# A change to a kernel

A Trainium2 kernel in raw Bass. Each change is traced through the code before it is run; then its result is given, and at the end why.

## The inputs

From the reference program:

~~~python
kernel_name = 'mk_seq_preln_d2_jaxref_r4_9a7f6c'
~~~

The reference program's inputs, by name, type and shape:

~~~text
L0_attn_hidden_states: float32 [2, 2048, 256]
L0_attn_Wq: float32 [256, 256]
L0_attn_bq: float32 [256]
L0_attn_Wk: float32 [256, 256]
L0_attn_bk: float32 [256]
L0_attn_Wv: float32 [256, 256]
L0_attn_bv: float32 [256]
L0_attn_Wo: float32 [256, 256]
L0_attn_bo: float32 [256]
L0_attn_rel_bias: float32 [32, 16]
L0_ffn_gate_w: float32 [8, 256]
L0_ffn_lb_bias: float32 [8]
L0_ffn_w1: float32 [8, 256, 256]
L0_ffn_w2: float32 [8, 256, 256]
L0_ffn_cfc: float32 [256, 256]
L0_ffn_cproj: float32 [256, 256]
L1_attn_Wq: float32 [256, 256]
L1_attn_Wk: float32 [64, 256]
L1_attn_Wv: float32 [64, 256]
L1_attn_Wo: float32 [256, 256]
L1_attn_q_gain: float32 [16]
L1_attn_pair_mix: float32 [8, 2, 2]
L1_ffn_w_gate: float32 [704, 256]
L1_ffn_w_up: float32 [704, 256]
L1_ffn_w_down: float32 [256, 704]
~~~

## The kernel

This version passes the check below. Parts that the changes do not touch are left out, as marked.

~~~python
from contextlib import ExitStack
import numpy as np
import concourse.bass as bass
from concourse import mybir
ALU = mybir.AluOpType
ACT = mybir.ActivationFunctionType
AX = mybir.AxisListType
F32 = mybir.dt.float32
BF16 = mybir.dt.bfloat16
I32 = mybir.dt.int32
U32 = mybir.dt.uint32
P = 128
# ... lines 13 to 15 left out
TPC = CH // P
# ... lines 17 to 30 left out
START = 1
# ... lines 32 to 44 left out
        self.eng, self.sem, self.per, self.base, self.n = eng, sem, per, done * per, 0
# ... lines 46 to 55 left out
class Norm:
# ... lines 57 to 77 left out
    def normalise(self, dve, c, st, x, s_xhat_free, n_free):
# ... lines 79 to 82 left out
        for t in range(TPC):
            dve.tensor_scalar(self.xhat[:, t], x[:, t], self.mv[:, t, 0:1], self.rstd[:, t:t + 1],
                              ALU.subtract, ALU.mult).then_inc(self.s_xhat, 1)
# ... lines 86 to 95 left out
def phase_qkv(nc, k, X_d, Wq, bq, Wk, bk, Wv, bv, rel_bias):
    with ExitStack() as ctx:
# ... lines 98 to 100 left out
        sem = lambda name: new_semaphore(nc, ctx, sems, name)
# ... lines 102 to 174 left out
        def _(pool):
# ... lines 176 to 178 left out
            for b in range(B):
                for cls in range(2):
                    pool.dma_start(k.LS[b * NH:(b + 1) * NH, cls],
                                   line[:, cls * D:(cls + 1) * D].unsqueeze(1).to_broadcast([NH, P, D])).then_inc(s_lstored, 16)
                pool.dma_start(k.BC[b * NG:(b + 1) * NG].rearrange("g c j -> (g c j)").unsqueeze(0),
# ... lines 184 to 186 left out
        def _(dve):
            dve.wait_ge(s_w, START + 16 * NLOAD)
            dve.tensor_scalar(bqs[:, :], bqk[:, 0], HD ** -0.5, None, ALU.mult).then_inc(s_bqs, 1)
# ... lines 190 to 195 left out
            dve.tensor_scalar(far[:, :, :, :], far[:, :, :, :], BIAS_GAIN, None, ALU.mult).then_inc(s_far, 1)
# ... lines 197 to 292 left out
def phase_attention(nc, k, Wgu, Wd):
# ... lines 294 to 315 left out
    with ExitStack() as ctx:
# ... lines 317 to 319 left out
        sem = lambda name: new_semaphore(nc, ctx, sems, name)
# ... lines 321 to 432 left out
        def _(pool):
            for par in range(2):
                pool.memset(kk[KR:KR + NPART, par].rearrange("r j t -> r (j t)"), 1.0).then_inc(s_ones, 1)
            def body(par, pair, more, more2):
                g = pair * 2 + par
                pool.wait_ge(s_kv[par], START + (pair + 1) * 16 * (2 + HG))
                for n, (qc, kt, pi) in enumerate(tiles):
                    if n in banded:
# ... lines 441 to 443 left out
                        pool.tensor_tensor(tile, tile, ee[:, par, 2 * pi:2 * pi + 2, e:e + hi - lo], ALU.mult).then_inc(s_band, 1)
# ... lines 445 to 462 left out
        def _(dve):
# ... lines 464 to 468 left out
            def shifts(par, g):
# ... lines 470 to 475 left out
                for side in range(2):
                    st.mark(dve.tensor_tensor(sh[:, :, side].rearrange("p c (j q) -> p c j q", j=HG),
                                              far[:, side].unsqueeze(1).unsqueeze(3).to_broadcast([P, CPB, HG, TPC]), m, ALU.subtract))
# ... lines 479 to 596 left out
def phase_experts(nc, k, X_in, X_out, Wo, bo, gate, lb, w1, w2):
# ... lines 598 to 602 left out
    with ExitStack() as ctx:
# ... lines 604 to 606 left out
        sem = lambda name: new_semaphore(nc, ctx, sems, name)
# ... lines 608 to 684 left out
        def _(pool):
            def add_bias(par, pair):
                pool.wait_ge(s_ld[par], START + (pair + 1) * 32)
                pool.tensor_tensor(x_sb[:, par], x_sb[:, par], bo_sb[:, :].unsqueeze(1).to_broadcast([P, TPC, D]), ALU.add).then_inc(s_bias, 1)
            def body(par, pair, more):
                c = pair * 2 + par
                for e in range(NX):
                    for m in range(KH):
                        pool.wait_ge(s_relu, START + c * NH2 + KH * e + m + 1)
                        pool.wait_ge(s_out, START + c * NOUT + max(e - 1, 0) * TPC)
                        pool.tensor_tensor(hh[:, e % 2, m], rl[:, m], rl[:, m], ALU.mult).then_inc(s_sq, 1)
# ... lines 696 to 734 left out
        def _(dve):
# ... lines 736 to 738 left out
            def attention_out(n, st):
                for t in range(TPC):
# ... lines 741 to 744 left out
                    dve.tensor_tensor(att[:, t].rearrange("p (h e) -> p h e", e=HD), heads[:, :, 0:HD],
                                      rec[:, t].unsqueeze(2).to_broadcast([P, NH, HD]), ALU.mult).then_inc(s_att, 1)
# ... lines 747 to 758 left out
            def gates(par, n, st):
# ... lines 760 to 762 left out
                st.mark(dve.tensor_tensor(z[:, :, :], lg[:, :, :], lb_sb[:, :].unsqueeze(1).to_broadcast([P, TPC, NE]), ALU.add))
# ... lines 764 to 772 left out
                for i in range(TOPK):
                    st.mark(dve.tensor_tensor(oh[:, i], iota[:, :].unsqueeze(1).to_broadcast([P, TPC, NE]),
                                              idf[:, :, i:i + 1].to_broadcast([P, TPC, NE]), ALU.is_equal))
# ... lines 776 to 779 left out
                st.mark(dve.tensor_tensor(ws[:, :, :], sg[:, :, :], mask[:, :, :], ALU.mult))
# ... lines 781 to 787 left out
                dve.tensor_tensor(we[:, par], ws[:, :, :], tot[:, 2].unsqueeze(2).to_broadcast([P, TPC, NE]), ALU.mult).then_inc(s_we, 1)
                st.end()
            def accumulate(par, c, e):
                for t in range(TPC):
                    dve.wait_ge(s_out, START + c * NOUT + e * TPC + t + 1)
                    if e < NE:
                        ins = dve.scalar_tensor_tensor(out=x_sb[:, par, t], in0=ps_o[:, t % 2, 0:D], scalar=we[:, par, t, e:e + 1],
                                                       in1=x_sb[:, par, t], op0=ALU.mult, op1=ALU.add)
# ... lines 796 to 887 left out
                        if e == 1:
                            turn_sums(1 - par, pair + par, c + 1)
                        if e == 2:
                            turn_att(c + 1)
                        if e == 3:
                            project(c + 1)
                        if e == 5:
                            transpose_tiles(pe, c + 1, norm, ps_t, ident, s_at1, c + 2, s_tp)
                        if e == 6:
                            gate_scores(1 - par, c + 1)
            pe.wait_ge(s_w, START + 16 * 6)
            turn_sums(0, 0, 0)
            turn_att(0)
            project(0)
            transpose_tiles(pe, 0, norm, ps_t, ident, s_at1, 1, s_tp)
            gate_scores(0, 0)
            pe.wait_ge(s_wx, START + 32)
            pairs(pe, body)
def phase_local(nc, k, X_in, X_out, Wq, Wk, Wv, Wo, gain, mix):
    NQ, NKV = 16, 4
    REP = NQ // NKV
    NHD = NQ + NKV
    QKV = (NHD + NKV) * HD
    W = 64
    PAD = 32
    RMS_EPS = 1e-6
    SAFE = 60.0
    with ExitStack() as ctx:
        sb = lambda name, shape, dt=F32: ctx.enter_context(nc.sbuf_tensor(name, shape, dt))
        psum = lambda name, shape: ctx.enter_context(nc.psum_tensor(name, shape, F32))
        sems = []
        sem = lambda name: new_semaphore(nc, ctx, sems, name)
        ident = sb("d_ident", [P, P])
        w_sb = sb("d_w", [P, KD, QKV])
        wo = sb("d_wo", [P, KD, D])
        gain_sb = sb("d_gain", [P, NQ])
        g20 = sb("d_scale", [P, NHD])
        shf = sb("d_shift", [P, 3, NQ])
        mix_sb = sb("d_mix", [P, NQ // 2, 2, 2])
        maskd = sb("d_mask", [P, P])
        maskp = sb("d_mask_prev", [P, W])
        x_sb = sb("d_x", [P, 2, TPC, D])
        x_add = sb("d_x_add", [P, TPC, D])
        tab = sb("d_tab", [P, 2, TPC, 2 * HD])
        pm = sb("d_mask_first", [P, 2, W])
        norm = Norm(nc, ctx, sems, "d")
        xT = sb("d_xT", [P, KD, CH])
        qk = sb("d_qk", [P, TPC, NHD * HD])
        sq = sb("d_sq", [P, TPC, NHD * HD])
        ss = sb("d_ss", [P, 5, TPC, NHD])
        nrm = sb("d_nrm", [P, TPC, NHD * HD])
        t1 = sb("d_t1", [P, TPC, NHD * HD])
        t2 = sb("d_t2", [P, TPC, NHD * HD])
        qp = sb("d_qp", [P, TPC, REP, NKV, PAD])
        kp = sb("d_kp", [P, TPC, NKV, PAD])
        qT = sb("d_qT", [P, 2, TPC, REP * P])
        kz = sb("d_kz", [P, 2, NKV, TPC + 1, P])
        vn = sb("d_vn", [P, 2, TPC + 1, NKV, VW])
        pd = sb("d_pd", [P, 2, 2, 2, REP * P])
        pq = sb("d_pq", [P, 2, 2, 2, REP * W])
        yT = sb("d_yT", [P, REP * P])
        small = sb("d_small_pool", [1, 2])
        rec = sb("d_rec", [P, TPC, REP * NKV])
        yn = sb("d_yn", [P, TPC, D])
        ma = sb("d_mix_a", [P, TPC, D])
        mb = sb("d_mix_b", [P, TPC, D])
        zz = sb("d_z", [P, TPC, D])
        zT = sb("d_zT", [P, KD, CH])
        ps_a = psum("d_ps_a", [P, 2, CH])
        ps_b = psum("d_ps_b", [P, 2, CH])
        ps_d = psum("d_ps_d", [P, 2, CH])
        ps_p = psum("d_ps_p", [P, CH])
        ps_y = psum("d_ps_y", [P, CH])
        s_w, s_set, s_pre = sem("d_w_loaded"), sem("d_set"), sem("d_prepared")
        s_ld, s_st = [sem("d_ld0"), sem("d_ld1")], sem("d_stored")
        s_res = sem("d_x_add_loaded")
        s_dve, s_pool = sem("d_dve_steps"), sem("d_pool_steps")
        s_tp, s_xT0, s_xT1 = sem("d_transposed"), sem("d_xT0_ready"), sem("d_xT1_ready")
        s_proj, s_qkv, s_sq, s_ms, s_rt, s_rr = sem("d_projected"), sem("d_qkv_ready"), sem("d_squares"), sem("d_mean_square"), sem("d_root"), sem("d_scales_ready")
        s_nrm, s_rope, s_qt, s_qT, s_kt = sem("d_normed"), sem("d_rotated"), sem("d_q_turned"), sem("d_qT_ready"), sem("d_k_turned")
# ... lines 968 to 973 stand in the diff
        block = ctx.enter_context(nc.Block())
        NW = 9
        @block.sync
        def _(sp):
            def load(par, pair):
                c = pair * 2 + par
                sp.dma_start(x_sb[:, par], X_in[bass.ds(c * CH, CH), :].rearrange("(t p) d -> p t d", p=P)).then_inc(s_ld[par], 16)
            def load_tables(par, pair):
                c = pair * 2 + par
                sp.dma_start(tab[:, par].rearrange("p t n -> p (t n)"), k.rope_d[bass.ds(c % CPB, 1)].squeeze(0)).then_inc(s_ld[par], 16)
                sp.dma_start(pm[:, par], k.first_d[bass.ds(c % CPB, 1)].squeeze(0)).then_inc(s_ld[par], 16)
            def body(par, pair, more):
                c = pair * 2 + par
                if not isinstance(pair, int):
# ... lines 988 to 994 stand in the diff
                sp.wait_ge(s_add, START + (c + 1) * TPC)
                sp.dma_start(X_out[bass.ds(c * CH, CH), :].rearrange("(t p) d -> p t d", p=P), x_add[:, :, :]).then_inc(s_st, 16)
            sp.dma_start(ident[:, :], k.ident_d).then_inc(s_w, 16)
            load(0, 0)
            load_tables(0, 0)
            load(1, 0)
            load_tables(1, 0)
            at = 0
            for w in (Wq, Wk, Wv):
                n = w.shape[1]
                sp.dma_start(w_sb[:, :, at:at + n], w.rearrange("(k p) m -> p k m", p=P)).then_inc(s_w, 16)
                at += n
            sp.dma_start(wo[:, :, :], Wo.rearrange("(k p) m -> p k m", p=P)).then_inc(s_w, 16)
            sp.dma_start(gain_sb[:, :], gain.partition_broadcast(P)).then_inc(s_w, 16)
            sp.dma_start(mix_sb[:, :, :, :].rearrange("p a b c -> p (a b c)"), mix.rearrange("a b c -> (a b c)").partition_broadcast(P)).then_inc(s_w, 16)
            sp.dma_start(maskd[:, :], k.mask_d).then_inc(s_w, 16)
            sp.dma_start(maskp[:, :], k.first_d[1]).then_inc(s_w, 16)
            pairs(sp, body)
            sp.wait_ge(s_st, START + 16 * NC)
        @block.gpsimd
        def _(pool):
            pool.memset(kz[:, :, :, :, :].rearrange("p a g t n -> p (a g t n)"), 0.0).then_inc(s_set, 1)
            pool.memset(vn[:, :, :, :, :].rearrange("p a t g n -> p (a t g n)"), 1.0).then_inc(s_set, 1)
            pool.memset(qp[:, :, :, :, :].rearrange("p t j g n -> p (t j g n)"), 0.0).then_inc(s_set, 1)
            pool.memset(kp[:, :, :, :].rearrange("p t g n -> p (t g n)"), 0.0).then_inc(s_set, 1)
            pool.memset(small[:, :], 0.0).then_inc(s_set, 1)
            pool.wait_ge(s_set, START + 5)
            pool.memset(kp[:, :, :, HD:HD + 1].rearrange("p t g n -> p (t g) n"), 1.0).then_inc(s_set, 1)
            pool.wait_ge(s_w, START + 16 * NW)
            def previous(par, n):
                pool.wait_ge(s_kT0, START + n * 2)
                pool.wait_ge(s_kT1, START + n * 2)
                pool.wait_ge(s_qkv, START + n * TPC)
                pool.tensor_tensor(small[:, 1:2], small[:, 0:1], small[:, 0:1], ALU.add)
                pool.tensor_copy(kz[:, par, :, 0], kz[:, 1 - par, :, TPC])
                pool.tensor_copy(vn[:, par, 0], vn[:, 1 - par, TPC]).then_inc(s_slot, 1)
            def squares(n):
                pool.wait_ge(s_qkv, START + n * TPC + TPC)
                pool.tensor_tensor(sq[:, :, :], qk[:, :, :], qk[:, :, :], ALU.mult).then_inc(s_sq, 1)
            def scale(n):
                pool.wait_ge(s_rr, START + n + 1)
                pool.wait_ge(s_rope, START + n)
                pool.tensor_tensor(nrm[:, :, :].rearrange("p t (h e) -> p (t h) e", e=HD), qk[:, :, :].rearrange("p t (h e) -> p (t h) e", e=HD),
                                   ss[:, 4].rearrange("p t h -> p (t h)").unsqueeze(2).to_broadcast([P, TPC * NHD, HD]), ALU.mult).then_inc(s_nrm, 1)
            def mask_prev(par, c, t, u):
                pool.wait_ge(s_ep, START + c * 8 + 2 * t + u + 1)
                m = pm[:, par] if t == 0 else maskp[:, :]
                tile = pq[:, t % 2, u].rearrange("p g (j q) -> p (g j) q", q=W)
                pool.tensor_tensor(tile, tile, m.unsqueeze(1).to_broadcast([P, 2 * REP, W]), ALU.mult).then_inc(s_mp, 1)
            def mix_pairs(c):
                st = Steps(pool, s_pool, 2, c)
                pool.wait_ge(s_yn, START + (c + 1) * TPC)
                for i, out in enumerate((ma, mb)):
                    for t in range(TPC):
                        y = yn[:, t].rearrange("p (a i e) -> p a i e", i=2, e=HD)[:, :, i]
                        ins = pool.tensor_tensor(out[:, t].rearrange("p (a o e) -> p a o e", o=2, e=HD), y.unsqueeze(2).to_broadcast([P, NQ // 2, 2, HD]),
                                                 mix_sb[:, :, :, i].unsqueeze(3).to_broadcast([P, NQ // 2, 2, HD]), ALU.mult)
                    st.mark(ins)
                st.wait()
                st.end()
                pool.wait_ge(s_zt, START + c)
                pool.tensor_tensor(zz[:, :, :], ma[:, :, :], mb[:, :, :], ALU.add).then_inc(s_z, 1)
            def body(par, pair, more):
                c = pair * 2 + par
                mask_prev(par, c, 2, 0)
                if more:
# ... lines 1061 to 1067 stand in the diff
                mix_pairs(c)
                if more:
                    for t in range(2):
                        for u in range(2):
                            mask_prev(1 - par, c + 1, t, u)
            squares(0)
            scale(0)
            pool.wait_ge(s_qkv, START + TPC)
            pool.memset(vn[:, 0, 0].rearrange("p g n -> p (g n)"), 1.0).then_inc(s_slot, 1)
            for t in range(2):
                for u in range(2):
                    mask_prev(0, 0, t, u)
            pairs(pool, body)
        @block.scalar
        def _(act):
            def copy_x(n):
                act.wait_ge(s_tp, START + n + 1)
                act.activation(xT[:, 0], ps_a[:, 0], ACT.Copy).then_inc(s_xT0, 1)
            def copy_qkv(par, n):
                act.wait_ge(s_nrm, START + n)
                for t in range(TPC):
                    act.wait_ge(s_proj, START + n * TPC + t + 1)
                    act.activation(vn[:, par, t + 1, :, 0:HD], ps_a[:, t % 2, NHD * HD:QKV].rearrange("p (g e) -> p g e", e=HD), ACT.Copy)
                    act.activation(qk[:, t], ps_a[:, t % 2, 0:NHD * HD], ACT.Copy).then_inc(s_qkv, 1)
            def root(n):
                act.wait_ge(s_ms, START + n + 1)
                act.activation(ss[:, 2], ss[:, 1], ACT.Sqrt).then_inc(s_rt, 1)
            def copy_q(par, n):
                for t in range(TPC):
                    act.wait_ge(s_qt, START + n * TPC + t + 1)
                    act.activation(qT[:, par, t], ps_a[:, t % 2], ACT.Copy).then_inc(s_qT, 1)
            def copy_k(par, n):
                act.wait_ge(s_kt, START + n + 1)
                for g in range(0, 2):
                    act.activation(kz[PAD * g:PAD * g + PAD, par, g, 1:TPC + 1], ps_a[PAD * g:PAD * g + PAD, 0].rearrange("p (t n) -> p t n", n=P),
                                   ACT.Copy).then_inc(s_kT0, 1)
            def exps(c, t, u):
                i = c * 8 + 2 * t + u
                act.wait_ge(s_d, START + i + 1)
                act.wait_ge(s_pv, START + c * TPC + max(t - 1, 0))
                act.activation(pd[:, t % 2, u], ps_d[:, :, :], ACT.Exp).then_inc(s_ed, 1)
                act.wait_ge(s_p, START + i + 1)
                act.activation(pq[:, t % 2, u].rearrange("p g n -> p (g n)"), ps_p[:, :], ACT.Exp).then_inc(s_ep, 1)
            def copy_y(c, t):
                act.wait_ge(s_pv, START + c * TPC + t + 1)
                act.wait_ge(s_yt, START + c * TPC + t)
                act.activation(yT[:, :], ps_y[:, :], ACT.Copy).then_inc(s_y, 1)
            def copy_z(c):
                act.wait_ge(s_zt, START + c + 1)
                act.activation(zT[:, 0], ps_b[:, 0], ACT.Copy).then_inc(s_zT0, 1)
            def body(par, pair, more):
                c = pair * 2 + par
                if more:
                    norm.on_scalar(act, c + 1)
                copy_y(c, 0)
                exps(c, 2, 0)
                if more:
                    copy_x(c + 1)
                    copy_qkv(1 - par, c + 1)
                exps(c, 2, 1)
                copy_y(c, 1)
                exps(c, 3, 0)
                if more:
                    root(c + 1)
                exps(c, 3, 1)
                copy_y(c, 2)
                copy_y(c, 3)
                if more:
                    copy_q(1 - par, c + 1)
                    copy_k(1 - par, c + 1)
                    exps(c + 1, 0, 0)
                    exps(c + 1, 0, 1)
                    exps(c + 1, 1, 0)
                copy_z(c)
                if more:
                    exps(c + 1, 1, 1)
            act.wait_ge(s_set, START + 6)
            norm.on_scalar(act, 0)
            copy_x(0)
            copy_qkv(0, 0)
            root(0)
            copy_q(0, 0)
            copy_k(0, 0)
            for t in range(2):
                for u in range(2):
                    exps(0, t, u)
            pairs(act, body)
        @block.vector
        def _(dve):
            RMS, ROT = 2, 3
            def steps(n):
                return Steps(dve, s_dve, Norm.STEPS + RMS + ROT, n)
            def copy_x(n):
                dve.wait_ge(s_tp, START + n + 1)
                dve.tensor_copy(xT[:, 1], ps_a[:, 1]).then_inc(s_xT1, 1)
            def mean_squares(n, st):
                dve.wait_ge(s_sq, START + n + 1)
                st.mark(dve.tensor_reduce(ss[:, 0], sq[:, :, :].rearrange("p t (h e) -> p t h e", e=HD), AX.X, ALU.add))
                st.wait()
                dve.tensor_scalar(ss[:, 1], ss[:, 0], 1.0 / HD, RMS_EPS, ALU.mult, ALU.add).then_inc(s_ms, 1)
            def scales(n, st):
                dve.wait_ge(s_rt, START + n + 1)
                st.mark(dve.reciprocal(ss[:, 3], ss[:, 2]))
                st.wait()
                dve.wait_ge(s_nrm, START + n)
                dve.tensor_tensor(ss[:, 4], ss[:, 3], g20[:, :].unsqueeze(1).to_broadcast([P, TPC, NHD]), ALU.mult).then_inc(s_rr, 1)
            def rotate(par, n, st):
                dve.wait_ge(s_nrm, START + n + 1)
                v = lambda a: a[:, :, :].rearrange("p t (h e) -> p t h e", e=HD)
                cs = lambda lo, hi: tab[:, par, :, lo:hi].unsqueeze(2).to_broadcast([P, TPC, NHD, hi - lo])
                half = HD // 2
                st.mark(dve.tensor_tensor(v(t1), v(nrm), cs(0, HD), ALU.mult))
                st.mark(dve.tensor_tensor(v(t2)[:, :, :, 0:half], v(nrm)[:, :, :, half:HD], cs(HD, HD + half), ALU.mult))
                st.mark(dve.tensor_tensor(v(t2)[:, :, :, half:HD], v(nrm)[:, :, :, 0:half], cs(HD + half, 2 * HD), ALU.mult))
                st.wait()
                dve.wait_ge(s_kt, START + n)
                for t in range(TPC):
                    dve.tensor_tensor(qp[:, t, :, :, 0:HD].rearrange("p j g e -> p g j e"), t1[:, t, 0:NQ * HD].rearrange("p (g j e) -> p g j e", g=NKV, e=HD),
                                      t2[:, t, 0:NQ * HD].rearrange("p (g j e) -> p g j e", g=NKV, e=HD), ALU.add)
                dve.tensor_tensor(kp[:, :, :, 0:HD], t1[:, :, NQ * HD:].rearrange("p t (g e) -> p t g e", e=HD),
                                  t2[:, :, NQ * HD:].rearrange("p t (g e) -> p t g e", e=HD), ALU.add).then_inc(s_rope, 1)
                st.end()
            def copy_k(par, n):
                dve.wait_ge(s_kt, START + n + 1)
                for g in range(2, 4):
                    dve.tensor_copy(kz[PAD * g:PAD * g + PAD, par, g, 1:TPC + 1], ps_a[PAD * g:PAD * g + PAD, 0].rearrange("p (t n) -> p t n", n=P)).then_inc(s_kT1, 1)
            def mask(c, t, u):
# ... lines 1195 to 1200 stand in the diff
                dve.reciprocal(rec[:, t], y[:, :, HD]).then_inc(s_pre, 1)
                dve.wait_ge(s_pre, START + 5 + c * TPC + t + 1)
                dve.tensor_tensor(yn[:, t].rearrange("p (g j e) -> p j g e", g=NKV, e=HD), ps_b[:, t % 2].rearrange("p (j g e) -> p j g e", j=REP, e=PAD)[:, :, :, 0:HD],
                                  rec[:, t].rearrange("p (j g) -> p j g", j=REP).unsqueeze(3).to_broadcast([P, REP, NKV, HD]), ALU.mult).then_inc(s_yn, 1)
            def copy_z(c):
                dve.wait_ge(s_zt, START + c + 1)
                dve.tensor_copy(zT[:, 1], ps_b[:, 1]).then_inc(s_zT1, 1)
            def add(c):
                dve.wait_ge(s_res, START + (c + 1) * 16)
                for t in range(TPC):
                    dve.wait_ge(s_o, START + c * TPC + t + 1)
                    dve.tensor_tensor(x_add[:, t], ps_b[:, t % 2, 0:D], x_add[:, t], ALU.add).then_inc(s_add, 1)
            def body(par, pair, more):
                c = pair * 2 + par
                st = steps(c + 1)
                if more:
                    dve.wait_ge(s_ld[1 - par], START + (pair + par + 1) * 48)
                    norm.statistics(dve, c + 1, st, x_sb[:, 1 - par])
                    norm.normalise(dve, c + 1, st, x_sb[:, 1 - par], s_tp, c + 1)
                    copy_x(c + 1)
                mask(c, 2, 0)
                norm_y(c, 0)
                mask(c, 2, 1)
                if more:
                    mean_squares(c + 1, st)
                mask(c, 3, 0)
                if more:
# ... lines 1228 to 1233 stand in the diff
                norm_y(c, 3)
                if more:
                    copy_k(1 - par, c + 1)
                    mask(c + 1, 0, 0)
                    mask(c + 1, 0, 1)
                    mask(c + 1, 1, 0)
                copy_z(c)
                add(c)
                if more:
                    mask(c + 1, 1, 1)
            dve.wait_ge(s_w, START + 16 * NW)
            dve.wait_ge(s_set, START + 6)
            dve.memset(g20[:, NQ:NHD], 1.0).then_inc(s_pre, 1)
            dve.tensor_scalar(g20[:, 0:NQ], gain_sb[:, :], HD ** -0.5, None, ALU.mult).then_inc(s_pre, 1)
            dve.tensor_scalar(shf[:, 0], gain_sb[:, :], HD ** 0.5, None, ALU.mult).then_inc(s_pre, 1)
            dve.wait_ge(s_pre, START + 3)
            dve.scalar_tensor_tensor(out=shf[:, 1], in0=shf[:, 0], scalar=-1.0, in1=shf[:, 0], op0=ALU.mult, op1=ALU.min).then_inc(s_pre, 1)
            dve.wait_ge(s_pre, START + 4)
            dve.tensor_scalar(shf[:, 2], shf[:, 1], SAFE, 0.0, ALU.add, ALU.min).then_inc(s_pre, 1)
            dve.wait_ge(s_pre, START + 5)
            for t in range(TPC):
                dve.tensor_copy(qp[:, t, :, :, HD].rearrange("p j g -> p g j"), shf[:, 2].rearrange("p (g j) -> p g j", g=NKV))
            st = steps(0)
            dve.wait_ge(s_ld[0], START + 48)
            norm.statistics(dve, 0, st, x_sb[:, 0])
            norm.normalise(dve, 0, st, x_sb[:, 0], s_tp, 0)
            copy_x(0)
            mean_squares(0, st)
            scales(0, st)
            rotate(0, 0, st)
            copy_k(0, 0)
            for t in range(2):
                for u in range(2):
                    mask(0, t, u)
            pairs(dve, body)
        @block.tensor
        def _(pe):
            def project(n):
                pe.wait_ge(s_xT0, START + n + 1)
                pe.wait_ge(s_xT1, START + n + 1)
                for t in range(TPC):
                    pe.wait_ge(s_qkv, START + n * TPC + max(t - 1, 0))
                    for kd in range(KD):
                        last = pe.matmul(ps_a[:, t % 2, 0:QKV], xT[:, kd, t * P:(t + 1) * P], w_sb[:, kd], start=(kd == 0), stop=(kd == KD - 1))
                    last.then_inc(s_proj, 1)
            def turn_q(n):
                pe.wait_ge(s_qkv, START + n * TPC + TPC)
                pe.wait_ge(s_rope, START + n + 1)
                for t in range(TPC):
                    pe.wait_ge(s_qT, START + n * TPC + max(t - 1, 0))
                    for j in range(REP):
                        last = pe.transpose(ps_a[:, t % 2, j * P:(j + 1) * P], qp[:, t, j].rearrange("p g n -> p (g n)"), ident[:, :])
                    last.then_inc(s_qt, 1)
            def turn_k(n):
                pe.wait_ge(s_qT, START + n * TPC + TPC - 1)
                for t in range(TPC):
                    last = pe.transpose(ps_a[:, 0, t * P:(t + 1) * P], kp[:, t].rearrange("p g n -> p (g n)"), ident[:, :])
                last.then_inc(s_kt, 1)
            def scores(par, c, t, u):
                i = c * 8 + 2 * t + u
                if t == 0 and u == 0:
                    pe.wait_ge(s_qT, START + (c + 1) * TPC)
                    pe.wait_ge(s_kT0, START + (c + 1) * 2)
                    pe.wait_ge(s_kT1, START + (c + 1) * 2)
                    pe.wait_ge(s_slot, START + c + 1)
                pe.wait_ge(s_ed, START + i)
                for g in range(2 * u, 2 * u + 2):
                    last = pe.matmul(ps_d[:, g % 2], kz[:, par, g, t + 1], qT[:, par, t], start=True, stop=True)
                last.then_inc(s_d, 1)
                pe.wait_ge(s_ep, START + i)
                for g in range(2 * u, 2 * u + 2):
                    last = pe.matmul(ps_p[:, (g % 2) * REP * W:(g % 2 + 1) * REP * W], kz[:, par, g, t],
                                     qT[:, par, t].rearrange("p (j q) -> p j q", q=P)[:, :, 0:W], start=True, stop=True)
# ... lines 1307 to 1313 stand in the diff
                for g in range(NKV):
                    last = pe.matmul(ps_y[VW * g:VW * g + VW, :].rearrange("p (j q) -> p j q", q=P)[:, :, 0:W], vn[:, par, t, g],
                                     pq[:, t % 2, g // 2, g % 2].rearrange("p (j q) -> p j q", q=W), start=False, stop=True, skip_group_check=True)
                last.then_inc(s_pv, 1)
            def turn_y(c, t):
                pe.wait_ge(s_y, START + c * TPC + t + 1)
                if t < 2:
                    pe.wait_ge(s_add, START + c * TPC)
                else:
                    pe.wait_ge(s_yn, START + c * TPC + t - 1)
                for j in range(REP):
                    last = pe.transpose(ps_b[:, t % 2, j * P:(j + 1) * P], yT[:, j * P:(j + 1) * P], ident[:, :])
                last.then_inc(s_yt, 1)
            def output(c):
                pe.wait_ge(s_yn, START + (c + 1) * TPC)
                pe.wait_ge(s_z, START + c + 1)
                for t in range(TPC):
                    for kd in range(KD):
                        last = pe.transpose(ps_b[:, kd, t * P:(t + 1) * P], zz[:, t, kd * P:(kd + 1) * P], ident[:, :])
                last.then_inc(s_zt, 1)
                pe.wait_ge(s_zT0, START + c + 1)
                pe.wait_ge(s_zT1, START + c + 1)
                for t in range(TPC):
                    pe.wait_ge(s_add, START + c * TPC + max(t - 1, 0))
                    for kd in range(KD):
                        last = pe.matmul(ps_b[:, t % 2, 0:D], zT[:, kd, t * P:(t + 1) * P], wo[:, kd], start=(kd == 0), stop=(kd == KD - 1))
                    last.then_inc(s_o, 1)
            def body(par, pair, more):
                c = pair * 2 + par
                products(par, c, 0)
                scores(par, c, 2, 0)
                if more:
                    pe.wait_ge(s_kT0, START + (c + 1) * 2)
                    transpose_tiles(pe, c + 1, norm, ps_a, ident, s_kT1, (c + 1) * 2, s_tp)
                turn_y(c, 0)
                if more:
                    project(c + 1)
                scores(par, c, 2, 1)
                products(par, c, 1)
                scores(par, c, 3, 0)
                turn_y(c, 1)
                scores(par, c, 3, 1)
                products(par, c, 2)
                turn_y(c, 2)
                products(par, c, 3)
                if more:
                    turn_q(c + 1)
                turn_y(c, 3)
                if more:
                    turn_k(c + 1)
                    scores(1 - par, c + 1, 0, 0)
                    scores(1 - par, c + 1, 0, 1)
                    scores(1 - par, c + 1, 1, 0)
                output(c)
                if more:
                    scores(1 - par, c + 1, 1, 1)
            pe.wait_ge(s_w, START + 16 * NW)
            transpose_tiles(pe, 0, norm, ps_a, ident, s_kT1, 0, s_tp)
            project(0)
            turn_q(0)
            turn_k(0)
            for t in range(2):
                for u in range(2):
                    scores(0, 0, t, u)
            pairs(pe, body)
class Fp4:
    BLOCK = 16
    SHORT = 1.0 - 2.0 ** -24
    MAGIC = 1.5 * 2.0 ** 22
    EXPONENT = 0x7F800000
    @classmethod
    def blocks(cls, a):
        return a.rearrange("p (b e) -> p b e", e=cls.BLOCK)
    @classmethod
    def scales(cls, dve, st, x, small):
        st.mark(dve.tensor_reduce(small[:, 0], cls.blocks(x), AX.X, ALU.max, apply_absolute_value=True))
        st.wait()
        st.mark(dve.tensor_scalar(small[:, 1], small[:, 0], 1.0 / 6.0, 1e-12, ALU.mult, ALU.max))
        st.wait()
        st.mark(dve.reciprocal(small[:, 2], small[:, 1]))
        st.wait()
        return dve.tensor_scalar(small[:, 3], small[:, 2], cls.SHORT, None, ALU.mult)
    @classmethod
    def times(cls, eng, out, x, scale):
        n = scale.shape[-1]
        return eng.tensor_tensor(cls.blocks(out), cls.blocks(x), scale.unsqueeze(2).to_broadcast([P, n, cls.BLOCK]), ALU.mult)
    @classmethod
    def round(cls, dve, st, xn, m):
        st.mark(dve.tensor_scalar(m.bitcast(I32), xn.bitcast(I32), cls.EXPONENT, None, ALU.bitwise_and))
        st.wait()
        st.mark(dve.tensor_scalar(m, m, 1.0, cls.MAGIC, ALU.max, ALU.mult))
# ... lines 1405 to 1409 left out
def phase_fp4(nc, k, X_in, X_out, I2, IW):
# ... lines 1411 to 1416 left out
    with ExitStack() as ctx:
# ... lines 1418 to 1420 left out
        sem = lambda name: new_semaphore(nc, ctx, sems, name)
# ... lines 1422 to 1560 left out
        def _(dve):
# ... lines 1562 to 1571 left out
            def h_scales(i, b, st):
                for a in range(2):
# ... lines 1574 to 1576 left out
                    dve.tensor_tensor(h[:, b, at], ps_u[:, a, 0:HALF], sg[:, b, at], ALU.mult).then_inc(s_h, 1)
# ... lines 1578 to 1704 left out
    before = (kq + P < window).astype(np.float32)[:, :window]
# ... lines 1706 to 1771 left out
~~~

## The check

Each version is built for the chip and then run in the instruction-level simulator with its race detector on. The run must end, and the outputs must be finite and agree with the reference within bounds. A version can fail by a data race, a semaphore race, a deadlock, NaN or inf, wrong values, a read of memory that it has not written, or a refusal by the build. The simulator fills memory that was never written with NaN and refuses most reads of bytes that still belong to an earlier tile. The race detector takes semaphore waits and drains, with what follows from them, as order. Queue order serves between TensorE's matmuls and transposes, except in the row-tile case below; on another engine it does not order a compute instruction's write after an earlier compute instruction's read, whatever the distance. It also counts as data races, when nothing orders them, two engines on one PSUM bank and 32-partition quadrant, reads included; two matmuls from different row tiles of one tiling mode into one bank and quadrant; and two Pool instructions in which different Q7 cores both read or both write the same 16 partitions, the cores being counted from each operand's start partition. A wait on an engine's compute instruction covers its earlier compute instructions. Most reads of SBUF or PSUM bytes last written under another tensor's name are refused, padding included.

## Change 1, to the kernel above

~~~diff
--- before.py
+++ after.py
@@ -968,6 +968,7 @@
         s_kT0, s_kT1, s_slot = sem("d_kT0_ready"), sem("d_kT1_ready"), sem("d_previous_ready")
         s_d, s_p, s_ed, s_ep = sem("d_scores"), sem("d_scores_prev"), sem("d_exp"), sem("d_exp_prev")
         s_md, s_mp, s_pv, s_y = sem("d_masked"), sem("d_masked_prev"), sem("d_pv"), sem("d_y_copied")
+        s_mpl = sem("d_masked_prev_last")
         s_yt, s_yn, s_z, s_zt = sem("d_y_turned"), sem("d_y_normed"), sem("d_mixed"), sem("d_z_turned")
         s_zT0, s_zT1, s_o, s_add = sem("d_zT0_ready"), sem("d_zT1_ready"), sem("d_out_ready"), sem("d_added")
         start_semaphores(nc, sems)
@@ -988,7 +989,7 @@
                     sp.wait_ge(norm.s_xhat, START + (c + 1) * TPC)
                     load(par, pair + 1)
                     sp.wait_ge(s_rope, START + c + 1)
-                    sp.wait_ge(s_mp, START + c * 8 + 2)
+                    sp.wait_ge(s_mp, START + c * 7 + 2)
                     load_tables(par, pair + 1)
                 sp.wait_ge(s_st, START + c * 16)
                 sp.dma_start(x_add[:, :, :], X_in[bass.ds(c * CH, CH), :].rearrange("(t p) d -> p t d", p=P)).then_inc(s_res, 16)
@@ -1061,7 +1062,6 @@
                     squares(c + 1)
                 mask_prev(par, c, 2, 1)
                 mask_prev(par, c, 3, 0)
-                mask_prev(par, c, 3, 1)
                 if more:
                     scale(c + 1)
                     previous(1 - par, c + 1)
@@ -1195,6 +1195,10 @@
                 dve.wait_ge(s_ed, START + c * 8 + 2 * t + u + 1)
                 tile = pd[:, t % 2, u].rearrange("p g (j q) -> p (g j) q", q=P)
                 dve.tensor_tensor(tile, tile, maskd[:, :].unsqueeze(1).to_broadcast([P, 2 * REP, P]), ALU.mult).then_inc(s_md, 1)
+            def mask_prev(c):
+                dve.wait_ge(s_ep, START + c * 8 + 2 * (TPC - 1) + 2)
+                tile = pq[:, (TPC - 1) % 2, 1].rearrange("p g (j q) -> p (g j) q", q=W)
+                dve.tensor_tensor(tile, tile, maskp[:, :].unsqueeze(1).to_broadcast([P, 2 * REP, W]), ALU.mult).then_inc(s_mpl, 1)
             def norm_y(c, t):
                 dve.wait_ge(s_yt, START + c * TPC + t + 1)
                 y = ps_b[:, t % 2].rearrange("p (n e) -> p n e", e=PAD)
@@ -1228,6 +1232,7 @@
                     scales(c + 1, st)
                 norm_y(c, 1)
                 mask(c, 3, 1)
+                mask_prev(c)
                 norm_y(c, 2)
                 if more:
                     rotate(1 - par, c + 1, st)
@@ -1307,7 +1312,9 @@
                 last.then_inc(s_p, 1)
             def products(par, c, t):
                 pe.wait_ge(s_md, START + c * 8 + 2 * t + 2)
-                pe.wait_ge(s_mp, START + c * 8 + 2 * t + 2)
+                pe.wait_ge(s_mp, START + c * 7 + min(2 * t + 2, 7))
+                if t == TPC - 1:
+                    pe.wait_ge(s_mpl, START + c + 1)
                 pe.wait_ge(s_y, START + c * TPC + t)
                 for g in range(NKV):
                     pe.matmul(ps_y[VW * g:VW * g + VW, :], vn[:, par, t + 1, g], pd[:, t % 2, g // 2, g % 2], start=True, stop=False, skip_group_check=True)
~~~

### Trace

1. The diff, hunk by hunk.
- Hunk 1 adds the semaphore `s_mpl`.
- Hunk 2 changes the sync engine's wait before `load_tables` from `c * 8 + 2` to `c * 7 + 2` on `s_mp`.
- Hunk 3 removes Pool's `mask_prev(par, c, 3, 1)`.
- Hunk 4 adds a DVE `mask_prev(c)` on `pq[:, 1, 1]` with `maskp`, which increments `s_mpl`.
- Hunk 5 calls it between `mask(c, 3, 1)` and `norm_y(c, 2)`.
- Hunk 6 changes the TensorE waits in `products` to `c * 7 + min(2 * t + 2, 7)`, plus `s_mpl >= START + c + 1` at t = 3.

2. New semaphore. `s_mpl = sem(...)` stands before `start_semaphores(nc, sems)`, so it enters the same list and gets the same start value as the others. This phase names 43 semaphores besides those of `Norm`, and the Trainium skill's overview page gives 256 per core. Only DVE increments `s_mpl`, once per chunk, and only TensorE waits on it. That closes.

3. Counts of `s_mp`, less START. The Pool prologue masks (0,0), (0,1), (1,0), (1,1) of chunk 0, giving 1 to 4. Body c = 0 does (2,0), (2,1), (3,0), giving 5, 6, 7, and then four masks of chunk 1, giving 8 to 11. In general chunk c owns 7c+1 to 7c+7. `products` at t = 0 waits for 7c+2, at t = 1 for 7c+4, at t = 2 for 7c+6, and at t = 3 for 7c+7. For c = 1 these are 9, 11, 13 and 14, and 14 is (3,0). The last chunk has no `more` branch, but its three body masks still run, so 7(c+1) is reached. Each threshold names exactly the tiles that `products` reads, apart from (3,1).

4. Tile (3,1). `products(par, c, 3)` reads `pq[:, 1, 0]` and `pq[:, 1, 1]`. The first is covered by 7c+7. For the second, the DVE call number c+1 raises `s_mpl` to c+1, and TensorE waits for START + c + 1. The call is unconditional in the body, so it also runs on the last chunk.

5. Does the DVE read follow the exp? `dve.wait_ge(s_ep, START + c * 8 + 2 * (TPC - 1) + 2)` depends on TPC. The four products and `exps(c, 3, 1)` use t up to 3, and `c * 8` with two per t gives TPC = 4. The threshold is 8c+8, which is the increment of `exps(c, 3, 1)` with i = 8c+7. That is the writer of `pq[:, 3 % 2, 1]`. ScalarE still does all eight exps per chunk, so the `s_ep` numbering keeps its factor of 8.

6. Could the new DVE write meet an older or later access to `pq[:, 1, 1]`? The earlier user is tile (1,1): Pool masks it, and `products(c, 1)` waits for 7c+4. `exps(c, 3, 1)` then waits for `s_pv` at 4c+2, and DVE waits for that exp. The next writer is `exps(c + 1, 1, 1)`, which waits for `s_pv` at 4(c+1)+0. That is `products(c, 3)`, which itself waited for `s_mpl`. The chain is complete on both sides.

7. Operands of the new instruction. `pq[:, 1, 1]` is [P, 2, REP*W], and rearranged it is [P, 8, 64] with REP = 4. `maskp` is [P, 64], broadcast to [P, 8, 64]. Both are F32 in SBUF from partition 0, so both inputs start in one quadrant, which avoids the hang condition of the Trainium skill's VectorE page. `maskp` is one of the NW = 9 loads (ident, three weights, wo, gain, mix, maskd, maskp), and DVE waits for `START + 16 * NW` before anything else. The old Pool call at t = 3 took `maskp` too, since `pm` serves only t == 0. The values are the same.

8. Sync wait. `pm[:, par]` is read by the masks (0,0) and (0,1) of chunk c, which raise `s_mp` to 7c+1 and 7c+2. The wait for `c * 7 + 2` covers both before `load_tables` overwrites `pm`. `tab` is still covered by `s_rope`. The sync body and `products` are the only waits on `s_mp` in this phase.

9. What went away with the removed Pool call: Pool's wait for `s_ep` at 8c+8. Does anything behind it need that wait? Next come `scale(c + 1)` and `previous(1 - par, c + 1)`.
- `scale` writes `nrm`, guarded by `s_rope` at c+1, and reads `ss[:, 4]` after `s_rr`.
- `previous` writes `kz[:, 1 - par, :, 0]` and `vn[:, 1 - par, 0]`, whose last readers are the t = 0 scores and products of chunk c-1.
- Pool has still waited for `s_ep` of (c,3,0), which follows `scores(c, 3, 0)` and so all TensorE work of chunk c-1.
- Its sources are guarded by `s_kT0`, `s_kT1` and `s_qkv`.

10. `mix_pairs(c)` rewrites `ma` and `mb`, which Pool read in the sum of chunk c-1. TensorE's `output(c - 1)` waits for `s_z` at c, and `scores(c, 1, 1)` and `scores(c, 2, 0)` come later. Pool's first mask in body c waits for the exp of (2,0), so the order survives without the removed wait. `small` is likewise ordered through `s_slot` and the next chunk's scores.

11. Can the new DVE wait deadlock? `exps(c, 3, 1)` needs `s_d` and `s_p` from `scores(c, 3, 1)`, and `s_pv` at 4c+2. On TensorE those scores come before `products(c, 2)` and need `s_ed`/`s_ep` at 8c+7 and `turn_y(c, 1)`. The latter needs `copy_y(c, 1)`, which is ahead of `exps(c, 3, 0)` on ScalarE. `root(c + 1)` needs `s_ms`, which DVE raises before `mask(c, 3, 0)`. Nothing in that chain needs `norm_y(c, 2)` or anything later on DVE. From DVE, `products(c, 3)` needs nothing later than `mask_prev`, which precedes `norm_y(c, 2)`. There is no cycle.

12. DVE neighbours. `mask(c, 3, 1)` works on `pd`, and `norm_y(c, 2)` on `ps_b`, `rec` and `yn`. Neither shares bytes with `pq`, and no PSUM bank is added. The DVE helper's name is local to the vector block, so Pool's four-argument `mask_prev` is untouched.

13. Weighing. No fault was found. The riskiest new access is the DVE in-place write of `pq[:, 1, 1]` with TensorE's later read. `pe.wait_ge(s_mpl, START + c + 1)` closes it on the reader side, and the `s_ep` wait at 8c+8 on the writer side. The forecast is a run that ends with correct values.

Verdict before the run: it passes the check (chance of passing: 94 in 100).

### Result

The version passed the check.

## Why change 1 passed

A near version failed with a semaphore race:

~~~text
SemaphoreRace: DVE (I-18998) increments semaphore 213:d_masked_prev from 8 to 9 and is not ordered after PE (I-19567)'s wait for it >= 7, which can be met by Pool (I-18216) (incremented it to 7) and also by this update: on hardware the wait may pass after either.
~~~

From that version to this one:

~~~diff
--- before.py
+++ after.py
@@ -969,4 +969,5 @@
         s_d, s_p, s_ed, s_ep = sem("d_scores"), sem("d_scores_prev"), sem("d_exp"), sem("d_exp_prev")
         s_md, s_mp, s_pv, s_y = sem("d_masked"), sem("d_masked_prev"), sem("d_pv"), sem("d_y_copied")
+        s_mpl = sem("d_masked_prev_last")
         s_yt, s_yn, s_z, s_zt = sem("d_y_turned"), sem("d_y_normed"), sem("d_mixed"), sem("d_z_turned")
         s_zT0, s_zT1, s_o, s_add = sem("d_zT0_ready"), sem("d_zT1_ready"), sem("d_out_ready"), sem("d_added")
@@ -989,5 +990,5 @@
                     load(par, pair + 1)
                     sp.wait_ge(s_rope, START + c + 1)
-                    sp.wait_ge(s_mp, START + c * 8 + 2)
+                    sp.wait_ge(s_mp, START + c * 7 + 2)
                     load_tables(par, pair + 1)
                 sp.wait_ge(s_st, START + c * 16)
@@ -1198,5 +1199,5 @@
                 dve.wait_ge(s_ep, START + c * 8 + 2 * (TPC - 1) + 2)
                 tile = pq[:, (TPC - 1) % 2, 1].rearrange("p g (j q) -> p (g j) q", q=W)
-                dve.tensor_tensor(tile, tile, maskp[:, :].unsqueeze(1).to_broadcast([P, 2 * REP, W]), ALU.mult).then_inc(s_mp, 1)
+                dve.tensor_tensor(tile, tile, maskp[:, :].unsqueeze(1).to_broadcast([P, 2 * REP, W]), ALU.mult).then_inc(s_mpl, 1)
             def norm_y(c, t):
                 dve.wait_ge(s_yt, START + c * TPC + t + 1)
@@ -1312,5 +1313,7 @@
             def products(par, c, t):
                 pe.wait_ge(s_md, START + c * 8 + 2 * t + 2)
-                pe.wait_ge(s_mp, START + c * 8 + 2 * t + 2)
+                pe.wait_ge(s_mp, START + c * 7 + min(2 * t + 2, 7))
+                if t == TPC - 1:
+                    pe.wait_ge(s_mpl, START + c + 1)
                 pe.wait_ge(s_y, START + c * TPC + t)
                 for g in range(NKV):
~~~

The place most easily broken is the count `s_mp`. A tile's mask moved from Pool to DVE, and in the near version both engines incremented that semaphore. With START = 1, TensorE's wait for >= 7 is `products` at c = 0, t = 2. It is meant to be met by Pool's mask (2,1), very likely I-18216.

DVE's (3,1) mask waits only for `s_ep`. `exps(c, 3, 1)` needs `s_pv` at 4c+2 and `scores(c, 3, 1)`, which TensorE issues before `products(c, 2)`. Neither waits for Pool's (2,1) or (3,0). DVE could therefore supply one of the counts, and TensorE could read `pq[:, 0, 1]` before its mask. The message names exactly this: DVE's step from 8 to 9 is not ordered after the wait.

The passing version sends DVE's increment to `s_mpl`. Pool alone raises `s_mp`, seven times a chunk, so `c * 7 + min(2 * t + 2, 7)` can be met only by Pool's own masks. `pe.wait_ge(s_mpl, START + c + 1)` covers the tile that moved. The sync wait becomes `c * 7 + 2` to match the new rate. The rule about a wait that different increments can meet comes from the message. The early read on a chip is reasoned from the code, not run.

The trace in hindsight. The forecast was right. Steps 3 and 4 decided it: seven Pool increments per chunk give 7c+2, 7c+4, 7c+6 and 7c+7, and the moved tile has its own count. 

The gap is that the risk of two engines raising one semaphore was never put as a question. Step 2 notes a single incrementer for `s_mpl` but draws nothing for `s_mp`, and step 13 names the `pq[:, 1, 1]` write as riskiest instead. Steps 5 and 11 hold the facts that make the near version fail: DVE's mask waits only for the exp, whose scores precede `products(c, 2)`. The pass settles the ordering doubts of steps 6 and 9 in the simulator.

To carry over. When one of several counted steps moves to another engine, check whether a wait for a middle count could be met by the moved step's increment. If it could, look for a separate semaphore and recount every wait on the old one at its new rate.
